# A change to a kernel

A Trainium2 kernel in raw Bass. Each change is traced through the code before it is run; then its result is given, and at the end why.

## The kernel

This version passes the check below. Parts that the changes do not touch are left out, as marked.

~~~python
from contextlib import ExitStack
import concourse.bass as bass
from concourse import mybir
from concourse.alu_op_type import AluOpType as ALU
F32 = mybir.dt.float32
F32R = mybir.dt.float32r
I32 = mybir.dt.int32
ACT = mybir.ActivationFunctionType
AX = mybir.AxisListType
P = 128
HEADS = 16
EPS = 1e-5
def graph_block_program(nc, x, xT, adj, adjT, wqT, wkT, wvT, woT, router_w, router_b, expert_w,
                        gamma, beta, out):
    B, N, D = x.shape
    E = router_w.shape[2]
    C = D // P
# ... lines 18 to 24 stand in the diff
    conv_dram = nc.dram_tensor("conv_scratch", (P, B, D), F32, kind="Internal").ap()
    with ExitStack() as ctx:
        def sem(name):
            return ctx.enter_context(nc.semaphore(name))
        expert_of = ctx.enter_context(nc.sbuf_tensor("expert_of", [1, B], I32))
        moments = ctx.enter_context(nc.sbuf_tensor("moments", [P, E * 2 * D], F32))
        ident = ctx.enter_context(nc.sbuf_tensor("ident", [P, P], F32))
        constants = ctx.enter_context(nc.sbuf_tensor("constants", [P, 2], F32))
        ones, minus_half = constants[:, 0:1], constants[:, 1:2]
        bank = [ctx.enter_context(nc.psum_tensor(f"bank{i}", [P, 512], F32)) for i in range(8)]
        ps_heads = bank[0:4]
        ps_a, ps_b, ps_c, ps_small = bank[4:8]
        p1 = ExitStack()
        def sb(name, shape, dt=F32):
            return p1.enter_context(nc.sbuf_tensor(name, shape, dt))
# ... lines 40 to 51 stand in the diff
        oT_hi = sb("oT_hi", [P, C, P], F32R)
        oT_lo = sb("oT_lo", [P, C, P], F32R)
        x1 = sb("x1", [P, 2, D])
        yT_hi = sb("yT_hi", [P, 2, C, P], F32R)
# ... lines 56 to 62 stand in the diff
        row_sum = sb("row_sum", [P, 2, HEADS])
        inv_sum = sb("inv_sum", [P, HEADS])
        norm = sb("norm", [P, 10])
        stats, mean_var, var_eps, rstd = norm[:, 0:6], norm[:, 6:8], norm[:, 8:9], norm[:, 9:10]
        sums = sb("sums", [P, C])
        router = sb("router", [1, 4 * E + 3])
        rb, logits, ranked, rank = (router[:, i * E:(i + 1) * E] for i in range(4))
        top, best, neg_best = (router[:, i:i + 1] for i in range(4 * E, 4 * E + 3))
        ld_w = [sem(f"ld_w{i}") for i in range(4)]
        ld_const = sem("ld_const")
        ld_expert = sem("ld_expert")
        moments_cleared = sem("moments_cleared")
        st_expert = sem("st_expert")
# ... lines 76 to 86 stand in the diff
        x_split = sem("x_split")
        x_rounded = sem("x_rounded")
        moments_added = sem("moments_added")
        rstd_made = sem("rstd_made")
        scores_done = sem("scores_done")
        qk_done = sem("qk_done")
        v_done = sem("v_done")
        turned = sem("turned")
        pv_done = sem("pv_done")
        proj_done = sem("proj_done")
        y_done = sem("y_done")
        router_done = sem("router_done")
        conv_done = sem("conv_done")
        qk_copied = sem("qk_copied")
        v_copied = sem("v_copied")
        probT_copied = sem("probT_copied")
        exp_done = sem("exp_done")
        oT_rounded = sem("oT_rounded")
        y_rounded = sem("y_rounded")
        conv_copied = sem("conv_copied")
        squared = sem("squared")
        w_rounded = sem("w_rounded")
        w_split = sem("w_split")
        biased = sem("biased")
        max_found = sem("max_found")
        max_doubled = sem("max_doubled")
        abs_found = sem("abs_found")
        sum_inverted = sem("sum_inverted")
        zero_rows_out = sem("zero_rows_out")
        normalised = sem("normalised")
        oT_split = sem("oT_split")
        residual_added = sem("residual_added")
        stats_taken = sem("stats_taken")
        stats_passed = sem("stats_passed")
        stats_joined = sem("stats_joined")
        var_ready = sem("var_ready")
        x1_ready = sem("x1_ready")
        sums_copied = sem("sums_copied")
        y_split = sem("y_split")
        expert_rounded = sem("expert_rounded")
        expert_split = sem("expert_split")
        logits_made = sem("logits_made")
        top_found = sem("top_found")
        ranked_made = sem("ranked_made")
# ... lines 131 to 152 stand in the diff
        READY = 4 + E
        phase_one = ExitStack()
        block = phase_one.enter_context(nc.Block())
        @block.sync
        def _(sp):
            def load_xT(pair):
                wait(sp, x_split, pair)
                sp.dma_start(xT_in[:, :, :], xT[:, bass.ds(pair, 1), :].rearrange(
                    "p g (c n) -> p (g c) n", c=C)).then_inc(ld_xT, 16)
# ... lines 162 to 174 stand in the diff
                    wait(sp, x1_ready, b + 1)
                    par = pv_mod(u, -3, 2)
                    sp.dma_start(x1_dram[:, bass.ds(b, 1), :].rearrange("p b d -> p (b d)"),
                                 x1[:, par, :]).then_inc(st_x1[par], 16)
# ... lines 179 to 201 stand in the diff
                    e = sp.value_load(expert_of[0:1, bass.ds(b, 1)], min_val=0, max_val=E - 1)
                    if isinstance(b, int) and b == 0:
                        sp.wait_ge(st_expert, 32 * E)
                    wait(sp, conv_done, b)
                    sp.dma_start(expert_hi[:, :, :].bitcast(F32), expert_hi_dram[bass.ds(e, 1), :, :, :].rearrange(
# ... lines 207 to 220 stand in the diff
                        sp.wait_ge(expert_split, e)
                        sp.dma_start(expert_hi_dram[e - 1, :, :, :],
                                     expert_hi[:, :, :].bitcast(F32)).then_inc(st_expert, 16)
                        sp.dma_start(expert_lo_dram[e - 1, :, :, :],
                                     expert_lo[:, :, :].bitcast(F32)).then_inc(st_expert, 16)
                    if e < E:
                        sp.dma_start(moments[:, 0:C * D], expert_w[:, e * C * D:(e + 1) * C * D]
                                     ).then_inc(ld_expert, 16)
# ... lines 229 to 239 stand in the diff
                pool.memset(rank[:, e:e + 1], float(E - e)).then_inc(pool_ready, 1)
            pool.wait_ge(pool_zeroed, 1)
# ... lines 242 to 257 stand in the diff
                    if isinstance(b, int) and b == 0:
                        pool.wait_ge(moments_cleared, 1)
                    wait(pool, squared, b + 1)
# ... lines 261 to 272 stand in the diff
                                       ALU.pow).then_inc(rstd_made, 1)
            run_slots(pool, slot, -4)
        @block.tensor
        def _(pe):
            def mm(dst, lhsT, rhs, start, stop):
                return pe.matmul(dst, lhsT, rhs, start=start, stop=stop)
            def mm3(dst, lhs, rhs):
                n = len(lhs)
                for i, ((lh, ll), (rh, rl)) in enumerate(zip(lhs, rhs)):
                    mm(dst, lh, rh, i == 0, False)
                    mm(dst, lh, rl, False, False)
                    last = mm(dst, ll, rh, False, i == n - 1)
# ... lines 285 to 318 stand in the diff
                        return
                    if c == 0:
                        wait(pe, normalised, b + 1)
                        if live(t):
                            wait(pe, biased, HPC * (t + 1))
                        wait(pe, probT_copied, C * b)
                    for h in range(HPC):
                        last = pe.transpose(ps_heads[c][:, h * P:(h + 1) * P],
                                            prob[:, pv_mod(u, -1, 2), HPC * c + h, :], ident[:, :])
                    last.then_inc(turned, 1)
                def times_v(c):
                    b = t - 1
                    if not live(b):
                        return
                    if c == 0:
                        wait(pe, v_copied, b + 1)
                        wait(pe, y_split, b - 1)
                    wait(pe, probT_copied, C * b + c + 1)
                    for h in range(HPC):
                        col = (HPC * c + h) * HD
                        last = mm(ps_c[HD * h:HD * h + HD, c * P:(c + 1) * P],
                                  v[:, pv_mod(u, -1, 4), col:col + HD], probT[:, HPC * c + h, :], True, True)
# ... lines 341 to 364 stand in the diff
                turn(1)
                turn(2)
                turn(3)
                b = t - 3
# ... lines 369 to 375 stand in the diff
                        wait(pe, y_split, b)
                    wait(pe, expert_known, b)
# ... lines 378 to 392 stand in the diff
                        [(w_hi["o"][:, j, :], w_lo["o"][:, j, :]) for j in range(C)]).then_inc(proj_done, 1)
                b, y2 = t - 4, u % 2
                if live(b):
                    if live(t + 2):
                        wait(pe, v_copied, t + 3)
                    else:
                        wait(pe, squared, b)
                    wait(pe, ld_hi, (b + 1) * 16)
                    for c in range(C):
                        mm(ps_a[:, :], yT_hi[:, y2, c, :], expert_hi[:, c, :], c == 0, False)
                        mm(ps_a[:, :], yT_lo[:, y2, c, :], expert_hi[:, c, :], False, False)
                    wait(pe, ld_lo, (b + 1) * 16)
                    for c in range(C):
                        last = mm(ps_a[:, :], yT_hi[:, y2, c, :], expert_lo[:, c, :], False, c == C - 1)
                    last.then_inc(conv_done, 1)
                b = t - 3
                if live(b):
                    if isinstance(b, int) and b == 0:
                        pe.wait_ge(ld_const, 32)
                    wait(pe, y_split, b + 1)
                    for c in range(C):
                        last = mm(ps_small[0:1, P + 2:P + 2 + E], sums[:, c:c + 1],
                                  rw[:, c, :], c == 0, c == C - 1)
# ... lines 416 to 433 stand in the diff
                        wait(act, turned, C * (t - 1) + c + 1)
                        wait(act, pv_done, t - 1)
                        act.activation(probT[:, HPC * c:HPC * (c + 1), :].rearrange("p h n -> p (h n)"),
                                       ps_heads[c][:, :], ACT.Copy).then_inc(probT_copied, 1)
                def exps(b, par2, h0, h1):
                    if live(b):
                        for h in range(h0, h1):
                            last = act.activation(prob[:, par2, h, :], prob[:, par2, h, :], ACT.Exp,
                                                  bias=neg_max2[:, par2, h:h + 1], scale=2.0,
                                                  accum_out=row_sum[:, par2, h:h + 1])
                        if h1 == HEADS:
                            last.then_inc(exp_done, 1)
                b = t - 2
                if live(b):
                    wait(act, pv_done, b + 1)
                    wait(act, proj_done, b)
# ... lines 450 to 457 stand in the diff
                    act.activation(v[:, pv_mod(u, 2, 4), :], ps_a[:, :], ACT.Copy).then_inc(v_copied, 1)
                for c in range(C):
                    copy_turned(c)
                b = t - 3
                if live(b):
                    y2 = pv_mod(u, -3, 2)
                    wait(act, y_done, b + 1)
                    wait(act, conv_done, b - 1)
                    act.activation(yT_hi[:, y2, 0:C - 1, :], ps_c[:, 0:(C - 1) * Y].rearrange(
                        "p (c n) -> p c n", c=C - 1)[:, :, 0:P], ACT.Copy)
                    act.activation(yT_hi[:, y2, C - 1, :], ps_small[:, 0:P], ACT.Copy).then_inc(y_rounded, 1)
                if live(t):
                    wait(act, abs_found, t + 1)
                    wait(act, max_doubled, t + 1)
# ... lines 472 to 485 stand in the diff
                dve.wait_ge(ld_w[i], 16)
                stage = prob[:, i % 2, :, :].rearrange("p h m -> p (h m)")
                hi = w_hi[k][:, :, :].rearrange("p c d -> p (c d)")
                dve.tensor_copy(hi, stage).then_inc(w_rounded, 1)
                dve.wait_ge(w_rounded, i + 1)
                dve.tensor_tensor(w_lo[k][:, :, :].rearrange("p c d -> p (c d)"), stage,
                                  hi.bitcast(F32), ALU.subtract).then_inc(w_split, 1)
            dve.wait_ge(w_split, 4)
            dve.wait_ge(pool_ready, READY)
            dve.wait_ge(ld_const, 32)
            def split_expert(e):
                dve.wait_ge(ld_expert, 16 * (e + 1))
                if e:
                    dve.wait_ge(st_expert, 32 * e)
                hi = expert_hi[:, :, :].rearrange("p c d -> p (c d)")
                dve.tensor_copy(hi, moments[:, 0:C * D]).then_inc(expert_rounded, 1)
                dve.wait_ge(expert_rounded, e + 1)
                dve.tensor_tensor(expert_lo[:, :, :].rearrange("p c d -> p (c d)"), moments[:, 0:C * D],
                                  hi.bitcast(F32), ALU.subtract).then_inc(expert_split, 1)
# ... lines 505 to 513 stand in the diff
                    wait(dve, proj_done, b)
                    dve.tensor_tensor(oT_lo[:, :, :].rearrange("p c n -> p (c n)"), ps_c[:, :],
                                      oT_hi[:, :, :].rearrange("p c n -> p (c n)").bitcast(F32),
# ... lines 517 to 530 stand in the diff
                    p2 = pv_mod(u, -1, 2)
                    wait(dve, exp_done, b + 1)
                    dve.reciprocal(inv_sum[:, :], row_sum[:, p2, :]).then_inc(sum_inverted, 1)
                    wait(dve, sum_inverted, b + 1)
                    dve.scalar_tensor_tensor(out=inv_sum[:, :], in0=abs_max[:, p2, :], scalar=0.0,
                                             in1=inv_sum[:, :], op0=ALU.not_equal,
                                             op1=ALU.mult).then_inc(zero_rows_out, 1)
                    wait(dve, zero_rows_out, b + 1)
                    dve.tensor_tensor(prob[:, p2, :, :], prob[:, p2, :, :],
                                      inv_sum[:, :].unsqueeze(2).to_broadcast([P, HEADS, P]),
                                      ALU.mult).then_inc(normalised, 1)
                if live(t):
                    wait(dve, biased, HPC * (t + 1))
                    dve.tensor_reduce(neg_max2[:, u % 2, :], prob[:, u % 2, :, :], AX.X, ALU.max,
                                      negate=True).then_inc(max_found, 1)
                    wait(dve, max_found, t + 1)
                    dve.tensor_scalar(neg_max2[:, u % 2, :], neg_max2[:, u % 2, :], 2.0, None,
                                      ALU.mult).then_inc(max_doubled, 1)
                    dve.tensor_reduce(abs_max[:, u % 2, :], prob[:, u % 2, :, :], AX.X, ALU.max,
                                      apply_absolute_value=True).then_inc(abs_found, 1)
                if isinstance(t, int) and -1 <= t <= E - 2:
                    split_expert(t + 1)
                b = t - 3
                if live(b):
                    y2 = pv_mod(u, -3, 2)
                    wait(dve, y_rounded, b + 1)
                    wide = ps_c[:, 0:(C - 1) * Y].rearrange("p (c n) -> p c n", c=C - 1)
                    dve.tensor_copy(sums[:, 0:C - 1], wide[:, :, P])
                    dve.tensor_copy(sums[:, C - 1:C], ps_small[:, P:Y]).then_inc(sums_copied, 1)
                    dve.tensor_tensor(yT_lo[:, y2, 0:C - 1, :], wide[:, :, 0:P],
                                      yT_hi[:, y2, 0:C - 1, :].bitcast(F32), ALU.subtract)
                    dve.tensor_tensor(yT_lo[:, y2, C - 1, :], ps_small[:, 0:P],
                                      yT_hi[:, y2, C - 1, :].bitcast(F32), ALU.subtract).then_inc(y_split, 1)
                b = t - 2
# ... lines 565 to 575 stand in the diff
                    wait(dve, stats_taken, b + 1)
                    dve.sem_inc(stats_passed)
                    dve.bn_aggr(mean_var[:, :], stats[:, :]).then_inc(stats_joined, 1)
                    wait(dve, stats_joined, b + 1)
                    dve.tensor_scalar(var_eps[:, :], mean_var[:, 1:2], EPS, None,
                                      ALU.add).then_inc(var_ready, 1)
                    wait(dve, rstd_made, b + 1)
                    dve.tensor_scalar(x1[:, p2, :], x1[:, p2, :], mean_var[:, 0:1], rstd[:, :],
                                      ALU.subtract, ALU.mult).then_inc(x1_ready, 1)
                b = t - 3
                if live(b):
                    wait(dve, router_done, b + 1)
                    dve.tensor_tensor(logits[:, :], ps_small[0:1, P + 2:P + 2 + E], rb[:, :],
                                      ALU.add).then_inc(logits_made, 1)
                    wait(dve, logits_made, b + 1)
                    dve.tensor_reduce(top[:, :], logits[:, :], AX.X, ALU.max).then_inc(top_found, 1)
                    wait(dve, top_found, b + 1)
                    dve.scalar_tensor_tensor(out=ranked[:, :], in0=logits[:, :], scalar=top[:, :],
# ... lines 594 to 601 left out
                    dve.tensor_scalar(expert_of[:, bass.ds(b, 1)], neg_best[:, :], float(E), None,
                                      ALU.add).then_inc(expert_known, 1)
            run_slots(dve, slot, -2)
# ... lines 605 to 607 left out
def phase_two(nc, ctx, v):
    (B, D, E, C, N) = (v[k] for k in ("B", "D", "E", "C", "N"))
# ... lines 610 to 613 left out
    moments, bank = v["moments"], v["bank"]
    G = 4
    NG = B // G
    RING = 8 if NG % 8 == 0 and NG > 8 else 4
# ... lines 618 to 620 left out
    assert NG % RING == 0 and NG > RING and G == 4
    def sb(name, shape, dt=F32):
        return ctx.enter_context(nc.sbuf_tensor(name, shape, dt))
    def sem(name):
        return ctx.enter_context(nc.semaphore(name))
# ... lines 626 to 633 left out
    number = sb("number", [1, B])
    is_expert = sb("is_expert", [1, E, B])
# ... lines 636 to 638 left out
    conv_in = sb("conv_in", [P, RING, G, D])
    x1_in = sb("x1_in", [P, RING, G, D])
# ... lines 641 to 668 left out
    def run_graphs(eng, graph, lag):
        for s in range(RING * G):
            graph(0, s, lambda n: 0 <= n < B)
        with eng.Fori(1, NG // RING, 1) as k:
            for s in range(RING * G):
                graph(k, s, lambda n: True)
        for s in range(lag):
            graph(NG // RING, s, lambda n: 0 <= n < B)
    def run_groups(eng, group, lag):
        for r in range(RING):
            group(0, r, lambda g: 0 <= g < NG)
        with eng.Fori(1, NG // RING, 1) as k:
# ... lines 681 to 684 left out
    def place(s, lag):
        at = (s - lag) % (RING * G)
        return at // G, at % G
    def wait_scaled(eng, g, j):
        if j < ACT_GRAPHS:
            eng.wait_ge(act_scaled, g * ACT_GRAPHS + j + 1)
        else:
            eng.wait_ge(dve_scaled, g * (G - ACT_GRAPHS) + j - ACT_GRAPHS + 1)
    block = ctx.enter_context(nc.Block())
    @block.sync
    def _(sp):
        sp.dma_start(gamma_t[:, :], v["gamma"].rearrange("p e c -> p (e c)")).then_inc(ld_bn, 16)
        sp.dma_start(beta_t[:, :], v["beta"].rearrange("p e c -> p (e c)")).then_inc(ld_bn, 16)
        def group(k, r, live):
            g = k * RING + r
            if live(g):
                if not isinstance(k, int) or k > 0:
                    sp.wait_ge(st_g[r], k * 16)
                sp.dma_start(conv_in[:, r, :, :], conv_dram[:, bass.ds(g * G, G), :]).then_inc(ld_g[r], 16)
                sp.dma_start(x1_in[:, r, :, :], x1_dram[:, bass.ds(g * G, G), :]).then_inc(ld_g[r], 16)
            if live(g - STORE_LAG):
                b, r2 = g - STORE_LAG, (r - STORE_LAG) % RING
                sp.wait_ge(finished, (b + 1) * G)
                sp.dma_start(out[bass.ds(b * G, G), :, :].rearrange("b n d -> n b d"),
                             x1_in[:, r2, :, :]).then_inc(st_g[r2], 16)
        run_groups(sp, group, STORE_LAG)
        for r in range(RING):
            sp.wait_ge(st_g[r], 16 * (NG // RING))
    @block.tensor
    def _(pe):
        for kind in range(2):
            for e in range(E):
                for j in range(C):
                    at = (e * 2 + kind) * D + j * P
                    pe.matmul(bank[kind][:, e * C + j:e * C + j + 1], moments[:, at:at + P], ones[:, :],
                              start=True, stop=True)
        pe.wait_ge(counted, 1)
        pe.matmul(bank[2][:, 0:E], ones[0:1, :].to_broadcast([1, P]), graphs[:, :], start=True,
                  stop=True).then_inc(summed, 1)
        pe.wait_ge(columns_ready, 1)
        def graph(k, s, live):
            n, (r, j) = k * (RING * G) + s, place(s, 0)
            if live(n):
# ... lines 728 to 731 left out
                for c in range(C):
                    last = pe.transpose(ps_turned[j][:, c * P:(c + 1) * P],
                                        conv_in[:, r, j, c * P:(c + 1) * P], ident[:, :])
                last.then_inc(turned, 1)
            m, (_, j) = n - 1, place(s, 1)
            if live(m):
# ... lines 738 to 740 left out
                for c in range(C):
                    last = pe.transpose(ps_back[j][:, c * P:(c + 1) * P], bnT[:, j, c, :], ident[:, :])
                last.then_inc(turned_back, 1)
        run_graphs(pe, graph, 1)
    @block.gpsimd
    def _(pool):
        pool.wait_ge(var_known, 1)
        pool.tensor_tensor(inv_std_t[:, :, :], var_t[:, :, :], minus_half[:, :].unsqueeze(2).to_broadcast(
            [P, E, C]), ALU.pow).then_inc(inverted, 1)
        def group(k, r, live):
# ... lines 751 to 754 left out
            pool.tensor_tensor(rstd[:, r % 4, :], var_eps[:, r % 2, :], minus_half[:, :].to_broadcast([P, G]),
# ... lines 756 to 758 left out
    def _(act):
        act.wait_ge(columns_ready, 1)
        def graph(k, s, live):
            n, (r, j) = k * (RING * G) + s, place(s, 0)
            if live(n) and j < ACT_GRAPHS:
# ... lines 764 to 766 left out
                e = act.value_load(expert_of[0:1, bass.ds(n, 1)], min_val=0, max_val=E - 1)
                for c in range(C):
                    column = bass.ds(e * C + c, 1)
                    last = act.activation(bnT[:, j, c, :], ps_turned[j][:, c * P:(c + 1) * P], ACT.Identity,
                                          bias=shift_t[:, column], scale=scale_t[:, column])
                last.then_inc(act_scaled, 1)
# ... lines 773 to 780 left out
    def _(dve):
# ... lines 782 to 788 left out
        per_node = inv_nodes[:, :].unsqueeze(2).to_broadcast([P, E, C])
# ... lines 790 to 794 left out
        step(dve.tensor_scalar(nodes[:, :], bank[2][:, 0:E], float(N), 1.0, ALU.mult, ALU.max))
# ... lines 796 to 802 left out
        step(dve.tensor_tensor(var_t[:, :, :], var_t[:, :, :], mean_sq_t[:, :, :], ALU.subtract))
# ... lines 804 to 807 left out
        dve.tensor_tensor(wide(shift_t), wide(beta_t), mean_t[:, :, :],
                          ALU.subtract).then_inc(columns_ready, 1)
# ... lines 810 to 816 left out
        def graph(k, s, live):
            n, (r, j) = k * (RING * G) + s, place(s, 0)
            if live(n) and j >= ACT_GRAPHS:
# ... lines 820 to 822 left out
                e = dve.value_load(expert_of[0:1, bass.ds(n, 1)], min_val=0, max_val=E - 1)
                for c in range(C):
                    column = bass.ds(e * C + c, 1)
                    last = dve.tensor_scalar(bnT[:, j, c, :], ps_turned[j][:, c * P:(c + 1) * P],
                                             scale_t[:, column], shift_t[:, column], ALU.mult, ALU.add)
                last.then_inc(dve_scaled, 1)
            m, (r, j) = n - JOIN_LAG, place(s, JOIN_LAG)
            g = k * RING + (s - JOIN_LAG) // G
            if live(m):
# ... lines 832 to 836 left out
                if j == G - 1:
                    dve.wait_ge(stats_taken, m + 1)
                    dve.sem_inc(dve_passed)
                    for i in range(G):
                        last = dve.bn_aggr(mean_var[:, r % 2, i, :], stats[:, i, :])
                    last.then_inc(stats_joined, 1)
# ... lines 843 to 849 left out
def kernel(x, adj, L0_gnn_Wq, L0_gnn_Wk, L0_gnn_Wv, L0_gnn_Wo, L1_gnn_router_w, L1_gnn_router_b,
# ... lines 851 to 854 left out
    x, adj = np.asarray(x), np.asarray(adj)
    B, N, D = x.shape
    E = L1_gnn_bn_gamma.shape[0]
    C = D // P
    def weight(w):
        w = np.asarray(w).T.reshape(C, P, D)
        return w.transpose(1, 0, 2).reshape(P, C * D)
    arrays = {
        "x": x,
        "xT": x.reshape(B // 2, 2 * N, C, P).transpose(3, 0, 2, 1).reshape(P, B // 2, C * 2 * N),
        "adj": adj,
        "adjT": adj.transpose(2, 0, 1),
# ... lines 867 to 870 left out
        "expert_w": np.asarray(L1_gnn_expert_w).reshape(E, C, P, D).transpose(2, 0, 1, 3).reshape(P, E * C * D),
# ... lines 872 to 877 left out
    out = nc.dram_tensor("out", (B, N, D), F32, kind="ExternalOutput").ap()
# ... lines 879 to 881 left out
~~~

## The check

Each version is built for the chip and then run in the instruction-level simulator with its race detector on. The run must end, and the outputs must be finite and agree with the reference within bounds. A version can fail by a data race, a semaphore race, a deadlock, NaN or inf, wrong values, a read of memory that it has not written, or a refusal by the build. The simulator fills memory that was never written with NaN and refuses most reads of bytes that still belong to an earlier tile.

## Change 1, to the kernel above

~~~diff
--- before.py
+++ after.py
@@ -18,7 +18,7 @@
     HPC = HEADS // C
     HD = D // HEADS
     HALF_SCALE = 0.5 * float(D) ** -0.5
-    assert N == P and HD == 32 and B % 4 == 0 and B >= 20
+    assert N == P and HD == 32 and C == 4 and B % 8 == 0 and B >= 32
     x1_dram = nc.dram_tensor("x1_scratch", (P, B, D), F32, kind="Internal").ap()
     expert_hi_dram = nc.dram_tensor("expert_hi_scratch", (E, P, C, D), F32, kind="Internal").ap()
     expert_lo_dram = nc.dram_tensor("expert_lo_scratch", (E, P, C, D), F32, kind="Internal").ap()
@@ -40,12 +40,12 @@
         w_hi = {k: sb(f"w{k}_hi", [P, C, D], F32R) for k in "qkvo"}
         w_lo = {k: sb(f"w{k}_lo", [P, C, D], F32R) for k in "qkvo"}
         xT_in = sb("xT_in", [P, C, 2 * P])
-        xT_hi = sb("xT_hi", [P, 2, C, 2 * P], F32R)
-        xT_lo = sb("xT_lo", [P, 2, C, 2 * P], F32R)
-        x_in = sb("x_in", [P, 2, D])
-        adj_in = sb("adj_in", [P, 2, 2, P])
-        adjT_in = sb("adjT_in", [P, 2, 2, P + 1])
-        qk = sb("qk", [P, 2, C, 2, 2 * P])
+        xT_hi = sb("xT_hi", [P, 2, C, 4 * P], F32R)
+        xT_lo = sb("xT_lo", [P, 2, C, 4 * P], F32R)
+        x_in = sb("x_in", [P, D])
+        adj_in = sb("adj_in", [P, 2, P])
+        adjT_in = sb("adjT_in", [P, 2, P + 1])
+        qk = sb("qk", [P, 4, C, 2, P])
         v = sb("v", [P, 4, D])
         prob = sb("prob", [P, 2, HEADS, P])
         probT = sb("probT", [P, HEADS, P])
@@ -56,7 +56,7 @@
         yT_lo = sb("yT_lo", [P, 2, C, P], F32R)
         expert_hi = sb("expert_hi", [P, C, D], F32R)
         expert_lo = sb("expert_lo", [P, C, D], F32R)
-        conv = sb("conv", [P, 2, 2, D])
+        conv = sb("conv", [P, 2, D])
         rw = sb("rw", [P, C, E])
         neg_max2 = sb("neg_max2", [P, 2, HEADS])
         abs_max = sb("abs_max", [P, 2, HEADS])
@@ -76,11 +76,12 @@
         ld_hi = sem("ld_hi")
         ld_lo = sem("ld_lo")
         ld_xT = sem("ld_xT")
-        ld_x = [sem("ld_x0"), sem("ld_x1")]
+        ld_xT1 = sem("ld_xT1")
+        ld_x = sem("ld_x")
         ld_adj = [sem("ld_adj0"), sem("ld_adj1")]
         ld_adjT = [sem("ld_adjT0"), sem("ld_adjT1")]
         st_x1 = [sem("st_x1_0"), sem("st_x1_1")]
-        st_conv = [sem("st_conv0"), sem("st_conv1")]
+        st_conv = sem("st_conv")
         pool_zeroed = sem("pool_zeroed")
         pool_ready = sem("pool_ready")
         pool_passed = sem("pool_passed")
@@ -131,22 +132,25 @@
         best_found = sem("best_found")
         best_negated = sem("best_negated")
         expert_known = sem("expert_known")
-        SLOT_LOOP_START, SLOT_LOOP_END, SLOT_END = 8, B - 8, B + 5
+        SLOT_LOOP_START, SLOT_LOOP_END, SLOT_END = 8, B - 16, B + 5
         def run_slots(eng, slot, first):
             for t in range(first, SLOT_LOOP_START):
-                slot(t // 4, t % 4, lambda b: 0 <= b < B)
-            with eng.Fori(SLOT_LOOP_START // 4, SLOT_LOOP_END // 4, 1) as i:
-                for u in range(4):
-                    slot(i, u, lambda b: True)
+                slot(t // 4, t % 4, t // 4 % 2, lambda b: 0 <= b < B)
+            with eng.Fori(SLOT_LOOP_START // 8, SLOT_LOOP_END // 8, 1) as i:
+                for side in range(2):
+                    for u in range(4):
+                        slot(i * 2 + side, u, side, lambda b: True)
             for t in range(SLOT_LOOP_END, SLOT_END):
-                slot(t // 4, t % 4, lambda b: 0 <= b < B)
+                slot(t // 4, t % 4, t // 4 % 2, lambda b: 0 <= b < B)
         def wait(eng, s, value):
             if not isinstance(value, int) or value > 0:
                 eng.wait_ge(s, value)
         def half(i, u, k=0):
             return i * 2 + (u + k) // 2
-        def quarter(i, u, k=0):
-            return i + (u + k) // 4
+        def units(side, c, k):
+            return qk[:, :, c, k, :] if side == 0 else qk[:, c, :, k, :]
+        def graph_units(side, g, rows, c, k):
+            return qk[rows, g, c, k, :] if side == 0 else qk[rows, c, g, k, :]
         def pv_mod(u, k, m):
             return (u + k) % m
         Y = P + 1
@@ -162,13 +166,14 @@
             for i, (k, w) in enumerate(zip("vqko", (wvT, wqT, wkT, woT))):
                 if i == 1:
                     load_xT(0)
+                    sp.dma_start(conv[:, :, :].rearrange("p k d -> p (k d)"), xT[:, 1, :]).then_inc(ld_xT1, 16)
                 if i >= 2:
                     sp.wait_ge(w_split, i - 1)
                 sp.dma_start(prob[:, i % 2, :, :].rearrange("p h m -> p (h m)"),
                              w).then_inc(ld_w[i], 16)
             for dst, src in ((rw[:, :, :], router_w), (rb[:, :], router_b.unsqueeze(0))):
                 sp.dma_start(dst, src).then_inc(ld_const, 16)
-            def slot(i, u, live):
+            def slot(i, u, side, live):
                 t = i * 4 + u
                 b = t - 3
                 if live(b):
@@ -179,23 +184,20 @@
                 b = t - 5
                 if live(b):
                     wait(sp, conv_copied, b + 1)
-                    par = pv_mod(u, -5, 2)
                     sp.dma_start(conv_dram[:, bass.ds(b, 1), :].rearrange("p b d -> p (b d)"),
-                                 conv[:, par, 0, :]).then_inc(st_conv[par], 16)
-                if u % 2 == 0:
-                    g = half(i, u)
-                    pair = g + 1
-                    if live(2 * pair):
-                        par = (u // 2 + 1) % 2
-                        wait(sp, biased, 8 * g)
-                        sp.dma_start(adj_in[:, par, :, :], adj[bass.ds(2 * pair, 2), :, :].rearrange(
-                            "b n m -> n b m")).then_inc(ld_adj[par], 16)
-                    pair = g - 1
-                    if live(2 * pair):
-                        par = (u // 2 + 1) % 2
-                        wait(sp, y_done, 2 * g - 4)
-                        sp.dma_start(adjT_in[:, par, :, 0:P], adjT[:, bass.ds(2 * pair, 2), :]
-                                     ).then_inc(ld_adjT[par], 16)
+                                 conv[:, 0, :]).then_inc(st_conv, 16)
+                b = t + 1
+                if live(b):
+                    par = (u + 1) % 2
+                    wait(sp, biased, HPC * (b - 1))
+                    sp.dma_start(adj_in[:, par, :], adj[bass.ds(b, 1), :, :].rearrange(
+                        "b n m -> n (b m)")).then_inc(ld_adj[par], 16)
+                b = t - 2
+                if live(b):
+                    par = u % 2
+                    wait(sp, y_done, b - 1)
+                    sp.dma_start(adjT_in[:, par, 0:P], adjT[:, bass.ds(b, 1), :].rearrange(
+                        "m b n -> m (b n)")).then_inc(ld_adjT[par], 16)
                 b = t - 4
                 if live(b):
                     wait(sp, expert_known, b + 1)
@@ -207,14 +209,17 @@
                         "e p c d -> p (e c) d")).then_inc(ld_hi, 16)
                     sp.dma_start(expert_lo[:, :, :].bitcast(F32), expert_lo_dram[bass.ds(e, 1), :, :, :].rearrange(
                         "e p c d -> p (e c) d")).then_inc(ld_lo, 16)
-                if live(t):
-                    wait(sp, residual_added, t - 1)
-                    sp.dma_start(x_in[:, u % 2, :], x[bass.ds(t, 1), :, :].rearrange(
-                        "b n d -> n (b d)")).then_inc(ld_x[u % 2], 16)
-                if u % 2 == 0:
-                    g = half(i, u)
-                    if live(2 * (g + 3)) and (not isinstance(t, int) or g + 3 > 0):
-                        load_xT(g + 3)
+                b = t - 1
+                if live(b):
+                    wait(sp, residual_added, b)
+                    sp.dma_start(x_in[:, :], x[bass.ds(b, 1), :, :].rearrange(
+                        "b n d -> n (b d)")).then_inc(ld_x, 16)
+                if isinstance(t, int) and t == -4:
+                    load_xT(2)
+                if u >= 2:
+                    pair = i * 2 + u + 3
+                    if live(2 * pair):
+                        load_xT(pair)
                 if isinstance(t, int) and -2 <= t <= E - 2:
                     e = t + 2
                     if e >= 1:
@@ -229,11 +234,11 @@
             run_slots(sp, slot, -4)
             for par in range(2):
                 sp.wait_ge(st_x1[par], 16 * (B // 2))
-                sp.wait_ge(st_conv[par], 16 * (B // 2))
+            sp.wait_ge(st_conv, 16 * B)
         @block.gpsimd
         def _(pool):
             pool.memset(ident[:, :], 0.0).then_inc(pool_zeroed, 1)
-            pool.memset(adjT_in[:, :, :, P:P + 1], 1.0 / N).then_inc(pool_ready, 1)
+            pool.memset(adjT_in[:, :, P:P + 1], 1.0 / N).then_inc(pool_ready, 1)
             pool.memset(ones[:, :], 1.0).then_inc(pool_ready, 1)
             pool.memset(minus_half[:, :], -0.5).then_inc(pool_ready, 1)
             for e in range(E):
@@ -242,16 +247,23 @@
             pool.affine_select(out=ident[:, :], in_=ident[:, :], compare_op=ALU.not_equal, fill=1.0,
                                base=0, pattern=[[-1, P]], channel_multiplier=1).then_inc(pool_ready, 1)
             pool.wait_ge(pool_ready, READY - 1)
-            def split_xT(pair, par):
-                wait(pool, ld_xT, 16 * (pair + 1))
-                wait(pool, v_done, 2 * pair - 2)
-                wait(pool, qk_done, C * (pair - 1))
+            def split_xT(pair, par, at, staged):
+                if isinstance(pair, int) and pair == 1:
+                    pool.wait_ge(ld_xT1, 16)
+                else:
+                    wait(pool, ld_xT, 16 * (pair if not isinstance(pair, int) or pair else 1))
+                if at == 0:
+                    wait(pool, v_done, 2 * pair - 4)
+                    wait(pool, qk_done, 4 * pair - 8)
                 pool.sem_inc(pool_passed)
-                pool.tensor_copy(xT_hi[:, par, :, :], xT_in[:, :, :]).then_inc(x_rounded, 1)
+                part = slice(2 * P * at, 2 * P * at + 2 * P)
+                pool.tensor_copy(xT_hi[:, par, :, part], staged).then_inc(x_rounded, 1)
                 wait(pool, x_rounded, pair + 1)
-                pool.tensor_tensor(xT_lo[:, par, :, :], xT_in[:, :, :],
-                                   xT_hi[:, par, :, :].bitcast(F32), ALU.subtract).then_inc(x_split, 1)
-            def slot(i, u, live):
+                pool.tensor_tensor(xT_lo[:, par, :, part], staged,
+                                   xT_hi[:, par, :, part].bitcast(F32), ALU.subtract).then_inc(x_split, 1)
+            split_xT(0, 0, 0, xT_in[:, :, :])
+            split_xT(1, 0, 1, conv[:, :, :].rearrange("p k (c n) -> p (k c) n", c=C // 2))
+            def slot(i, u, side, live):
                 t = i * 4 + u
                 b = t - 5
                 if live(b):
@@ -261,12 +273,12 @@
                     e = pool.value_load(expert_of[0:1, bass.ds(b, 1)], min_val=0, max_val=E - 1)
                     wait(pool, moments_added, b)
                     acc = moments[:, bass.ds(e * 2 * D, 2 * D)]
-                    pool.tensor_tensor(acc, acc, conv[:, pv_mod(u, -5, 2), :, :].rearrange("p k d -> p (k d)"),
+                    pool.tensor_tensor(acc, acc, conv[:, :, :].rearrange("p k d -> p (k d)"),
                                        ALU.add).then_inc(moments_added, 1)
-                if u % 2 == 0:
-                    pair = half(i, u) + 2
-                    if live(2 * pair):
-                        split_xT(pair, (u // 2) % 2)
+                if u >= 2:
+                    pair = i * 2 + u + 2
+                    if live(2 * pair) and (not isinstance(t, int) or pair >= 2):
+                        split_xT(pair, side, u - 2, xT_in[:, :, :])
                 if live(t - 2):
                     wait(pool, var_ready, t - 1)
                     pool.tensor_tensor(rstd[:, :], var_eps[:, :], minus_half[:, 0:1],
@@ -285,34 +297,29 @@
                 return last
             pe.wait_ge(pool_ready, READY)
             pe.wait_ge(w_split, 3)
-            def slot(i, u, live):
+            def slot(i, u, side, live):
                 t = i * 4 + u
-                pair = half(i, u)
-                par = u // 2
+                quad_live = live(4 * (i + 1)) if isinstance(t, int) else True
                 def scores():
                     if not live(t):
                         return
-                    wait(pe, qk_copied, C * (pair + 1))
+                    wait(pe, qk_copied, 2 * C * (i + 1))
                     wait(pe, biased, HPC * t)
                     wait(pe, probT_copied, C * (t - 1))
-                    side = u % 2 * P
                     for c in range(C):
                         for h in range(HPC):
                             rows = slice(HD * h, HD * h + HD)
-                            last = mm(ps_heads[h][:, c * P:(c + 1) * P], qk[rows, par, c, 0, side:side + P],
-                                      qk[rows, par, c, 1, side:side + P], True, True)
+                            last = mm(ps_heads[h][:, c * P:(c + 1) * P], graph_units(side, u, rows, c, 0),
+                                      graph_units(side, u, rows, c, 1), True, True)
                     last.then_inc(scores_done, 1)
-                def project_qk(c, dst):
-                    nxt, npar = pair + 1, (par + 1) % 2
-                    if not live(2 * nxt):
+                def project(k, c, dst):
+                    if not quad_live:
                         return
-                    wait(pe, x_split, nxt + 1)
-                    for i, k in enumerate("qk"):
-                        last = mm3(dst[:, i * 2 * P:(i + 1) * 2 * P],
-                                   [(w_hi[k][:, j, c * P:(c + 1) * P], w_lo[k][:, j, c * P:(c + 1) * P])
-                                    for j in range(C)],
-                                   [(xT_hi[:, npar, j, :], xT_lo[:, npar, j, :]) for j in range(C)])
-                    last.then_inc(qk_done, 1)
+                    wait(pe, x_split, 2 * (i + 2))
+                    nxt = (side + 1) % 2
+                    mm3(dst[:, :],
+                        [(w_hi[k][:, j, c * P:(c + 1) * P], w_lo[k][:, j, c * P:(c + 1) * P]) for j in range(C)],
+                        [(xT_hi[:, nxt, j, :], xT_lo[:, nxt, j, :]) for j in range(C)]).then_inc(qk_done, 1)
                 def turn(c):
                     b = t - 1
                     if not live(b):
@@ -341,24 +348,29 @@
                     if c == C - 1:
                         last.then_inc(pv_done, 1)
                 scores()
-                if live(2 * (pair + 1)):
+                copied = 2 * C * (i + 1) + 2 * u
+                if quad_live:
                     if live(t - 5):
                         wait(pe, squared, t - 4)
                     else:
                         wait(pe, v_copied, t + 2)
-                project_qk((2 * u) % C, ps_a)
-                if live(2 * (pair + 1)):
+                        wait(pe, qk_copied, copied - 1)
+                project("q", u, ps_a)
+                if quad_live:
                     if live(t - 3):
                         wait(pe, residual_added, t - 2)
                     else:
-                        wait(pe, qk_copied, C * (pair + 1) + (2 * u) % C)
-                project_qk((2 * u) % C + 1, ps_b)
+                        wait(pe, qk_copied, copied)
+                project("k", u, ps_b)
                 b = t + 2
                 if live(b):
-                    nxt, npar = pair + 1, (par + 1) % 2
-                    wait(pe, qk_copied, C * nxt + (2 * u) % C + 1)
+                    xpar, at = (side + (u + 2) // 4) % 2, (u + 2) % 4 * P
+                    if quad_live:
+                        wait(pe, qk_copied, copied + 1)
+                    else:
+                        wait(pe, squared, t - 4)
                     mm3(ps_a[:, :],
-                        [(xT_hi[:, npar, j, u % 2 * P:u % 2 * P + P], xT_lo[:, npar, j, u % 2 * P:u % 2 * P + P])
+                        [(xT_hi[:, xpar, j, at:at + P], xT_lo[:, xpar, j, at:at + P])
                          for j in range(C)],
                         [(w_hi["v"][:, j, :], w_lo["v"][:, j, :]) for j in range(C)]).then_inc(v_done, 1)
                 turn(0)
@@ -369,7 +381,7 @@
                 if live(b):
                     p4 = pv_mod(u, -3, 4)
                     wait(pe, x1_ready, b + 1)
-                    wait(pe, ld_adjT[p4 // 2], 16 * (quarter(i, u, -3) + 1))
+                    wait(pe, ld_adjT[p4 % 2], 16 * (half(i, u, -3) + 1))
                     if live(t - 2):
                         wait(pe, oT_split, t - 1)
                     else:
@@ -378,15 +390,15 @@
                     for c in range(C):
                         lhsT = x1[:, p4 % 2, c * P:(c + 1) * P]
                         dst = ps_c[:, c * Y:(c + 1) * Y] if c < C - 1 else ps_small[:, 0:Y]
-                        last = mm(dst, lhsT, adjT_in[:, p4 // 2, p4 % 2, :], True, True)
+                        last = mm(dst, lhsT, adjT_in[:, p4 % 2, :], True, True)
                     last.then_inc(y_done, 1)
                 b = t - 2
                 if live(b):
                     wait(pe, oT_split, b + 1)
                     if isinstance(b, int) and b == 0:
                         pe.wait_ge(w_split, 4)
-                    if live(2 * (pair + 1)):
-                        wait(pe, qk_copied, C * (pair + 1) + (2 * u) % C + 2)
+                    if quad_live:
+                        wait(pe, qk_copied, copied + 2)
                     else:
                         wait(pe, residual_added, b)
                     mm3(ps_b[:, :], [(oT_hi[:, j, :], oT_lo[:, j, :]) for j in range(C)],
@@ -416,18 +428,17 @@
                     last.then_inc(router_done, 1)
                 for c in range(C):
                     times_v(c)
-            run_slots(pe, slot, -2)
+            run_slots(pe, slot, -4)
         @block.scalar
         def _(act):
-            def slot(i, u, live):
+            def slot(i, u, side, live):
                 t = i * 4 + u
-                pair, par = half(i, u), u // 2
-                nxt, npar = pair + 1, (par + 1) % 2
-                def copy_qk(c, src):
-                    if live(2 * nxt):
-                        wait(act, qk_done, C * nxt + c + 1)
-                        wait(act, scores_done, 2 * (nxt - 1))
-                        act.activation(qk[:, npar, c, :, :].rearrange("p k n -> p (k n)"), src[:, :],
+                quad_live = live(4 * (i + 1)) if isinstance(t, int) else True
+                def copy_projected(k, c, src):
+                    if quad_live:
+                        wait(act, qk_done, 2 * C * (i + 1) + 2 * c + k + 1)
+                        wait(act, scores_done, t + 1)
+                        act.activation(units((side + 1) % 2, c, k), src[:, :].rearrange("p (g n) -> p g n", g=4),
                                        ACT.Copy).then_inc(qk_copied, 1)
                 def copy_turned(c):
                     if live(t - 1):
@@ -450,8 +461,8 @@
                     act.activation(oT_hi[:, :, :].rearrange("p c n -> p (c n)"), ps_c[:, :],
                                    ACT.Copy).then_inc(oT_rounded, 1)
                 exps(t - 1, pv_mod(u, -1, 2), HEADS // 2, HEADS)
-                copy_qk((2 * u) % C, ps_a)
-                copy_qk((2 * u) % C + 1, ps_b)
+                copy_projected(0, u, ps_a)
+                copy_projected(1, u, ps_b)
                 if live(t + 2):
                     wait(act, v_done, t + 3)
                     wait(act, pv_done, t - 1)
@@ -472,14 +483,14 @@
                 exps(t, u % 2, 0, HEADS // 2)
                 b = t - 4
                 if live(b):
-                    p2 = u % 2
                     wait(act, conv_done, b + 1)
-                    if not isinstance(t, int) or b // 2 > 0:
-                        wait(act, st_conv[p2], 16 * half(i, u, -4))
-                    wait(act, moments_added, b - 1)
-                    act.activation(conv[:, p2, 0, :], ps_a[:, :], ACT.Copy).then_inc(conv_copied, 1)
-                    act.activation(conv[:, p2, 1, :], ps_a[:, :], ACT.Square).then_inc(squared, 1)
-            run_slots(act, slot, -2)
+                    if isinstance(t, int) and b == 0:
+                        act.wait_ge(x_split, 2)
+                    wait(act, st_conv, 16 * b)
+                    wait(act, moments_added, b)
+                    act.activation(conv[:, 0, :], ps_a[:, :], ACT.Copy).then_inc(conv_copied, 1)
+                    act.activation(conv[:, 1, :], ps_a[:, :], ACT.Square).then_inc(squared, 1)
+            run_slots(act, slot, -4)
         @block.vector
         def _(dve):
             for i, k in enumerate("vqko"):
@@ -505,9 +516,8 @@
                 if e == E - 1:
                     dve.wait_ge(expert_split, E)
                     dve.memset(moments[:, :], 0.0).then_inc(moments_cleared, 1)
-            def slot(i, u, live):
+            def slot(i, u, side, live):
                 t = i * 4 + u
-                pair, par = half(i, u), u // 2
                 b = t - 2
                 if live(b):
                     wait(dve, oT_rounded, b + 1)
@@ -517,14 +527,14 @@
                                       ALU.subtract).then_inc(oT_split, 1)
                 if live(t):
                     wait(dve, scores_done, t + 1)
-                    wait(dve, ld_adj[par], 16 * (quarter(i, u) + 1))
+                    wait(dve, ld_adj[u % 2], 16 * (half(i, u) + 1))
                     wait(dve, turned, C * (t - 1))
                     for h in range(HPC):
                         dve.scalar_tensor_tensor(
                             out=prob[:, u % 2, h:HEADS:HPC, :],
                             in0=ps_heads[h][:, :].rearrange("p (c m) -> p c m", c=C),
                             scalar=HALF_SCALE,
-                            in1=adj_in[:, par, u % 2, :].unsqueeze(1).to_broadcast([P, C, P]),
+                            in1=adj_in[:, u % 2, :].unsqueeze(1).to_broadcast([P, C, P]),
                             op0=ALU.mult, op1=ALU.add).then_inc(biased, 1)
                 b = t - 1
                 if live(b):
@@ -565,11 +575,11 @@
                 if live(b):
                     p2 = u % 2
                     wait(dve, proj_done, b + 1)
-                    wait(dve, ld_x[p2], 16 * (half(i, u, -2) + 1))
+                    wait(dve, ld_x, 16 * (b + 1))
                     wait(dve, y_done, b - 1)
                     if not isinstance(t, int) or b // 2 > 0:
                         wait(dve, st_x1[p2], 16 * half(i, u, -2))
-                    dve.tensor_tensor(x1[:, p2, :], ps_b[:, :], x_in[:, p2, :],
+                    dve.tensor_tensor(x1[:, p2, :], ps_b[:, :], x_in[:, :],
                                       ALU.add).then_inc(residual_added, 1)
                     wait(dve, residual_added, b + 1)
                     dve.bn_stats(stats[:, :], x1[:, p2, :]).then_inc(stats_taken, 1)
~~~

### Trace

1. Hunks in order.
- Assert: C == 4, B % 8 == 0, B >= 32.
- `xT_hi`/`xT_lo` grow to quads; `x_in`, `adj_in`, `adjT_in` and `conv` shrink; `qk` becomes [P,4,C,2,P].
- Semaphores: `ld_xT1` added; `ld_x` and `st_conv` become single.
- `run_slots`: eight slots per trip, with `side`; `units` and `graph_units` replace `quarter`.
- SP: pair 1 staged in `conv`; adj, adjT and x loaded per graph; `load_xT` at u >= 2.
- Pool: `split_xT` with `at` and `staged`, two calls before the slots.
- PE: one 512-column projection each into `ps_a` and `ps_b`; V from a quad half; first slot -4.
- ACT: `copy_projected`, single `conv`, first slot -4.
- DVE: new adj and x indices.

2. Space. `xT_hi`+`xT_lo` take 32768 bytes per partition (+16384); `conv` -4096, `x_in` -2048, `adj_in` -1024, `adjT_in` -1032, `qk` unchanged. Net +8184. With D=512, phase-one large tensors: weights 65536, xT_in 4096, xT halves 32768, x_in 2048, adj 1024, adjT 1032, qk 16384, v 8192, prob 16384, probT 8192, oT 4096, x1 4096, yT 8192, expert 16384, conv 4096: 192520. Small tensors at E=4: 644. Outside p1: moments 4096·E, ident 512, constants 8, expert_of 4·B. For E=4 the total is 210068 + 4B against about 208 KiB (which the Trainium skill's SBUF page gives as usable), leaving about 2,700 bytes, enough for B up to about 650. E=5 would exceed it. E and B are not printed, so a residual risk stays; E=4 fits.

3. Does the in-place `qk` scheme overwrite a live graph? On side 0, slot u reads `qk[rows, u, c, k, :]`; the next quad's copy in that slot writes `units(1, u, k)` = `qk[:, u, :, k, :]`, the same first index u, after `wait(act, scores_done, t + 1)`. Graphs u+1..3 use other first indices. On side 1 slot u reads second index u, and the copy writes `qk[:, :, u, k, :]`. Reading back: side 1 writes first=c, second=g and reads `[c, g]`; side 0 writes first=g, second=c and reads `[g, c]`. Scores wait for `2 * C * (i + 1)` copies: 8 at i=0, all from slots -4..-1. Closed by `scores_done`.

4. Which xT half? At i=-1, side = -1//1 % 2 = 1, so `nxt` is 0, where pairs 0 and 1 are split (`par`=0, `at`=0,1). Slots -2 and -1 split pairs 2 and 3 into side 1, columns 0 and 256. Slots 2 and 3 split pairs 4 and 5 into half 0. Before the overwrite, pair 4 waits `v_done` >= 4 and `qk_done` >= 8: all four V products of quad 0 and its eight projections. Pair 5 follows on the same queue behind those waits. PE waits `x_split` 2·(i+2): 2 at i=-1, 4 at i=0, 6 at i=1. V at t=-2 uses xpar (1+1)%2=0, at 0; at t=0 it uses half 0, columns 256. Correct.

5. Loading counts. `ld_xT` gets pairs 0, 2, 3, 4...: 16, 32, 48, 64. The wait is 16 for pair 0 and 16·pair from pair 2 on: 32, 48, 64. They agree. Each load waits `x_split` >= pair, so pair 2 waits for both initial splits and only one transfer is in flight on the semaphore. In the loop i reaches at most B/4-5, so pair 2i+6 starts at graph B-8, still live; the earlier loop end B-8 would have gone past it.

6. Pair 1 through `conv`: xT row 1 has 1024 words, as `conv` has. The view `p k (c n) -> p (k c) n` with c=2 gives [P,4,256], matching `xT_hi[:, 0, :, 256:512]`. Who may write `conv` next? ACT at b=0 waits `x_split` 2, after both Pool reads. Later writes wait `st_conv` 16·b and `moments_added` b, so both readers of the former graph are finished. Pool waits `squared`, after the copy on ACT's strict FIFO. One store is in flight, since the next needs ACT's copy, which needed the last store. Closed.

7. `ps_a`. Slot -4 projects q freely; slot -3 has copied=2 and waits `qk_copied` 1, the q copy of slot -4. Slot 0 has copied=8: `qk_copied` 7 and `v_copied` 2. Slot 4 waits 15 and `v_copied` 6. From slot 5, `squared` t-4 covers the conv of t-5. V waits copied+1, the q copy of its slot. In the last quad `quad_live` is false, and V at B-4, B-3 waits `squared` t-4, the preceding conv. Conv waits `v_copied`. No two accesses overlap.

8. `ps_b`. k waits `qk_copied` = copied, or from t=3 `residual_added` t-2, covering the projection of b=t-3. The output projection waits copied+2, or in the last quad `residual_added` b. Ordered. Each fp32 result is 512 columns, one bank, and mm3 starts one group with start=True.

9. Per-graph inputs. adj graph t+1 goes to parity (u+1)%2 after biased 4·t, covering graph t-1, the last user. DVE waits 16·(t//2+1) through `half`. adjT graph t-2 waits `y_done` t-3, covering graph t-4; PE's parity p4%2 and `half(i,u,-3)` match, with u=0 giving 2i-2. x graph t-1 waits `residual_added` t-1, covering t-2; DVE waits 16·(b+1). The column P of `adjT_in` is still set by Pool, and READY counts are unchanged.

10. Is there a cycle? SP in slot t now waits for `residual_added` t-1, DVE slot t, whose x was loaded in SP slot t-1, whose adj in slot t-1, and whose `split_expert(t+1)` data in slot t-1. PE's conv in slot t needs the expert load, which precedes the x load in SP's slot. `load_xT` in SP slot 2 (pair 5) needs Pool's pair 4, which needs `v_done` 4 from PE slot 1; that V needs ACT's q copy of slot 1, not SP slot 2. Pool splits before its `var_ready` wait. ACT's tail in slot t needs SP's conv store of graph t-5 and Pool's addition for it; these follow from ACT, DVE and SP work through slot t-1. In SP slot -1, pair 4 needs `x_split` 4, and pair 3 was loaded in slot -2. No cycle.

11. Names and signatures. All five `slot` functions take `side`. The removed definitions of `par`, `pair`, `nxt` and `quarter` have no surviving use in the printed lines; SP's x1 store defines its own `par`. `project` uses the slot's `i`, no longer shadowed. PE and ACT from -4 only add guarded work. The first V at t=-2 waits copied+1 = 5, supplied by the third ACT slot.

12. Forecast: the counts, halves and bank reuse agree on first, middle and last trips. The riskiest access is the in-place `qk` overwrite, closed by `wait(act, scores_done, t + 1)` with the alternating index. The remaining doubt is SBUF space, which closes for E=4. A pass is expected.

Verdict before the run: it passes the check (chance of passing: 85 in 100).

### Result

The version passed the check. It also gave the right result on a Trainium2 chip.

## Why change 1 passed

A near version failed with a data race:

~~~text
PsumBankConflict: PSUM bank conflict (core 0): Activation READ(bank4) and the earlier PE WRITE(bank4) both use PSUM bank 4, partitions 0-31, and nothing orders them: the earlier instruction is PE instruction #30 and engine Activation is only synchronized with PE instructions through #12.
Prior Instruction I-2200 :  PE Matmult out=[dt.float32@bank4_set:[[512, 128], [1, 512]]] in=[dt.float32r@xT_hi_set+512:[[4096, 128], [1, 512]], dt.float32r@wq_lo_set+640:[[2048, 128], [1, 128]]] start_tensor_calc=False stop_tensor_calc=False tile_size=(128, 128) tile_position=(0, 0) 
[cut]
~~~

From that version to this one:

~~~diff
--- before.py
+++ after.py
@@ -77,4 +77,5 @@
         ld_lo = sem("ld_lo")
         ld_xT = sem("ld_xT")
+        ld_xT1 = sem("ld_xT1")
         ld_x = sem("ld_x")
         ld_adj = [sem("ld_adj0"), sem("ld_adj1")]
@@ -166,5 +167,5 @@
                 if i == 1:
                     load_xT(0)
-                    sp.dma_start(conv[:, :, :].rearrange("p k d -> p (k d)"), xT[:, 1, :]).then_inc(ld_xT, 16)
+                    sp.dma_start(conv[:, :, :].rearrange("p k d -> p (k d)"), xT[:, 1, :]).then_inc(ld_xT1, 16)
                 if i >= 2:
                     sp.wait_ge(w_split, i - 1)
@@ -214,4 +215,6 @@
                     sp.dma_start(x_in[:, :], x[bass.ds(b, 1), :, :].rearrange(
                         "b n d -> n (b d)")).then_inc(ld_x, 16)
+                if isinstance(t, int) and t == -4:
+                    load_xT(2)
                 if u >= 2:
                     pair = i * 2 + u + 3
@@ -246,5 +249,8 @@
             pool.wait_ge(pool_ready, READY - 1)
             def split_xT(pair, par, at, staged):
-                wait(pool, ld_xT, 16 * (pair + 1))
+                if isinstance(pair, int) and pair == 1:
+                    pool.wait_ge(ld_xT1, 16)
+                else:
+                    wait(pool, ld_xT, 16 * (pair if not isinstance(pair, int) or pair else 1))
                 if at == 0:
                     wait(pool, v_done, 2 * pair - 4)
@@ -256,5 +262,4 @@
                 pool.tensor_tensor(xT_lo[:, par, :, part], staged,
                                    xT_hi[:, par, :, part].bitcast(F32), ALU.subtract).then_inc(x_split, 1)
-            pool.wait_ge(ld_xT, 32)
             split_xT(0, 0, 0, xT_in[:, :, :])
             split_xT(1, 0, 1, conv[:, :, :].rearrange("p k (c n) -> p (k c) n", c=C // 2))
@@ -350,4 +355,5 @@
                     else:
                         wait(pe, v_copied, t + 2)
+                        wait(pe, qk_copied, copied - 1)
                 project("q", u, ps_a)
                 if quad_live:
~~~

`ps_a` (`bank[4]`) could most easily have broken in the prologue, where PE projects q before any V product exists. In slot -3, `wait(pe, v_copied, t + 2)` asks for -1, and `wait` emits nothing unless the value is positive. `wait(pe, qk_copied, copied - 1)`, with `copied` = 2, therefore alone holds PE until ACT has copied slot -4's q.

The near version lacks that line, and its message fits. Slot -4 issues 12 matmuls for q and 12 for k. #30 is the sixth of slot -3's q: `wq_lo_set+640` is j=1, c=1, with `xT_hi_set+512`. ACT is synchronized through #12, the end of slot -4's q, so the read is `copy_projected(0, u, ps_a)` there. The part of the message shown gives no ACT operands, but this copy is the only one that fits.

Slot -2 has the same gap there (`v_copied` 0; the k wait of slot -3 covers only two copies), not run. From slot -1, `v_copied` 1 covers it through ACT's order; from slot 5, `squared` takes over.

The rule, from the PSUM page and the message: two engines on one bank and quadrant must be ordered. The page gives PE write against ScalarE read as a hardware error.

The trace in hindsight. Step 7 decided it: it says slot -3 "waits `qk_copied` 1, the q copy of slot -4", which is the order the near version lacks. Recounted: 192520 + 644 + 16384 + 520 gives 210068, and slot 4's `copied - 1` is 15. Step 12 ranked the in-place `qk` overwrite riskiest; its reason holds, but the near version broke at `ps_a`. Step 2 rested on E and B, which are not printed; the pass settles that the shapes used fit, and it bears out step 10's finding of no cycle.

To carry over. When a projection pipeline is regrouped and starts earlier, check in each prologue slot that the wait guarding a reused PSUM bank has a positive value and names the bank's latest reader, since a guard on a later product may emit nothing there.
